# A change to a kernel

A Trainium2 kernel in raw Bass. Each change is traced through the code before it is run; then its result is given, and at the end why.

## The inputs

The reference program's inputs, by name, type and shape:

~~~text
x: float32 [4, 1024, 64, 64]
L0_conv_w1: float32 [256, 1024, 1, 1]
L0_conv_g1: float32 [256]
L0_conv_b1: float32 [256]
L0_conv_m1: float32 [256]
L0_conv_v1: float32 [256]
L0_conv_w_off: float32 [18, 256, 3, 3]
L0_conv_b_off: float32 [18]
L0_conv_w2: float32 [256, 256, 3, 3]
L0_conv_g2: float32 [256]
L0_conv_b2: float32 [256]
L0_conv_m2: float32 [256]
L0_conv_v2: float32 [256]
L0_conv_w3: float32 [1024, 256, 1, 1]
L0_conv_g3: float32 [1024]
L0_conv_b3: float32 [1024]
L0_conv_m3: float32 [1024]
L0_conv_v3: float32 [1024]
L1_conv_mask: float32 [1, 4, 8, 8]
L1_conv_w1: float32 [256, 256, 1, 1]
L1_conv_w2: float32 [256, 64, 3, 3]
L1_conv_w3: float32 [1024, 64, 1, 1]
~~~

## The kernel

This version passes the check below. Parts that the changes do not touch are left out, as marked.

~~~python
from contextlib import ExitStack
import numpy as np
import concourse.bass as bass
from concourse import mybir
ALU = mybir.AluOpType
ACT = mybir.ActivationFunctionType
F32 = mybir.dt.float32
F32R = mybir.dt.float32r
I32 = mybir.dt.int32
U32 = mybir.dt.uint32
P = 128
IMG = 64
ROWS = 8
PIX = ROWS * IMG
BPI = IMG // ROWS
TILES = PIX // P
CIN, CMID = 1024, 256
KC, MC = CIN // P, CMID // P
TAPS = 9
NOFF = 2 * TAPS
SPAN = IMG + 3
ENTRY = 4 * CMID
GS = 8
EPS = 1e-5
# ... lines 25 to 33 stand in the diff
    NB = x.shape[0]
    with ExitStack() as ctx:
        def sb(name, shape, dt=F32):
            return ctx.enter_context(nc.sbuf_tensor(name, shape, dt))
        def sem(name):
            return ctx.enter_context(nc.semaphore(name))
        tables = nc.dram_tensor("corner_tables", (2, SPAN, SPAN, ENTRY), F32).ap()
        samples_dram = nc.dram_tensor("samples_dram", (NB, P, 5 * TILES * TAPS), F32).ap()
        w1_sb = sb("w1_sb", [P, KC, CMID])
        w2_hi = sb("w2_hi", [P, MC, TAPS, CMID], F32R)
        w2_lo = sb("w2_lo", [P, MC, TAPS, CMID], F32R)
# ... lines 45 to 53 stand in the diff
        bn_shift = sb("bn_shift", [P, 12])
        const_sb = sb("const_sb", [P, P + TILES * NOFF + 3 * NB])
        ident = const_sb[:, 0:P]
        base0 = const_sb[:, P:P + TILES * NOFF].rearrange("p (t c) -> p t c", t=TILES)
        row0, entry0, inner = (const_sb[:, P + TILES * NOFF + i * NB:P + TILES * NOFF + (i + 1) * NB]
# ... lines 59 to 63 left out
        scratch = sb("scratch", [P, PIX])
# ... lines 65 to 70 left out
        bn_tmp = scratch[:, 0:36].rearrange("p (i c) -> p i c", i=3)
        samples = sb("samples", [P, 5 * TILES * TAPS])
        samples_in = sb("samples_in", [P, 2, 5 * TILES * TAPS])
        corners = sb("corners", [P, GS, ENTRY])
        val = sb("val", [P, 2, TILES, CMID])
        valT_hi = sb("valT_hi", [P, MC, PIX], F32R)
# ... lines 77 to 86 stand in the diff
                     (4, 12, val_chunks),
# ... lines 88 to 95 stand in the diff
        psD = [ctx.enter_context(nc.psum_tensor(f"psD{i}", [P, 512], F32)) for i in range(2)]
        psR = [ctx.enter_context(nc.psum_tensor(f"psR{i}", [P, 512], F32)) for i in range(2)]
# ... lines 98 to 103 stand in the diff
        consts_in = sem("consts_in")
        zero_steps = sem("zero_steps")
        zeroed = sem("zeroed")
        border_zero = sem("border_zero")
        table1_zero = sem("table1_zero")
        staged = sem("staged")
        weights_split = sem("weights_split")
# ... lines 111 to 137 left out
        mask_in = [sem(f"mask_in{i}") for i in range(2)]
        mask_ready = sem("mask_ready")
        conv3_done = sem("conv3_done")
        y_sum = sem("y_sum")
# ... lines 142 to 152 stand in the diff
        out_stored = [sem(f"out_stored{i}") for i in range(4)]
        def pipeline(eng, step):
            ranges = {"A": (0, NB), "next A": (0, NB - 1), "T": (LAG_T, NB + LAG_T), "B": (LAG_B, NB + LAG_B),
                      "C": (LAG_C, NB + LAG_C), "E": (LAG_E, NB + LAG_E),
                      "after T": (LAG_T + 1, NB + LAG_T + 1), "next B": (LAG_B, NB + LAG_B - 1)}
            peeled = {0, LAG_B - 2, LAG_B, LAG_E, NB - 2, NB, NB + LAG_B - 2, NB + LAG_B}
# ... lines 159 to 172 left out
        def each(f, *args):
            return [lambda a=a: f(a) for a in args]
        block = ctx.enter_context(nc.Block())
        @block.sync
        def _(sp):
            sp.dma_start(const_sb[:], consts).then_inc(consts_in, 16)
            sp.dma_start(bn_sb[:], bn).then_inc(consts_in, 16)
            sp.dma_start(boff_sb[:], boff.partition_broadcast(P)).then_inc(consts_in, 16)
            sp.dma_start(w1_sb[:], w1).then_inc(w1_in, 16)
# ... lines 182 to 184 left out
            def step(s, par, on, low):
# ... lines 186 to 200 left out
                if low == 0:
                    sp.dma_start(woff_sb[:], woff).then_inc(weights_in, 16)
                    sp.wait_ge(zeroed, 1)
                    for r in (0, SPAN - 2):
                        rows = tables[0, r:r + 2].rearrange("r c e -> (r c e)").rearrange("(p f) -> p f", p=P)
                        sp.dma_start(rows, zero[:, 0:2 * SPAN * ENTRY // P]).then_inc(border_zero, 16)
# ... lines 207 to 210 left out
                if "C" in on:
                    c = s - LAG_C
                    cpar = 1 - par
                    if low - LAG_C >= 2:
                        sp.wait_ge(gb_ready, 2 * (c - 1))
                        sp.sem_inc(sp_waits, 1)
                    sp.dma_start(mask_sb[:, cpar], maskb[c]).then_inc(mask_in[cpar], 16)
                    if low > LAG_C:
                        sp.wait_ge(y_sum, KC * c)
                        sp.sem_inc(sp_waits, 1)
                    for q in range(4):
                        if q == 2:
                            load_second_half(sp, s, on, low)
                        if low - LAG_C >= 2:
                            sp.wait_ge(out_stored[q], 16 * (c - 1))
                            sp.sem_inc(sp_waits, 1)
# ... lines 227 to 229 left out
                if "after T" in on:
                    t = s - LAG_T - 1
                    sp.wait_ge(coord, N_CRD * (t + 1))
                    sp.sem_inc(sp_waits, 1)
                    sp.dma_start(samples_dram[t], samples[:]).then_inc(samples_stored, 16)
                if "next B" in on:
                    load_samples(sp, s - LAG_B + 1, 1 - par, low > LAG_B)
                if "A" in on:
# ... lines 238 to 244 stand in the diff
                        sp.dma_start(cells[:, bass.ds((s - 1) * part, part)], zero[:, 0:part]
                                     ).then_inc(table1_zero, 16)
                    if LAG_B - 2 <= low < LAG_B:
                        sp.dma_start(cells[:, bass.ds(s * part, part)], zero[:, 0:part]).then_inc(table1_zero, 16)
                    if low == 1:
# ... lines 250 to 256 stand in the diff
                        sp.wait_ge(fma, N_FMA * (s - LAG_C + 1))
                        sp.sem_inc(sp_waits, 1)
# ... lines 259 to 273 stand in the diff
                    sp.sem_inc(sp_waits, 1)
                    sp.dma_start(x_sb[:], x[s, :, KC // 2:, :]).then_inc(x_in, 16)
            def load_samples(sp, h, hpar, again):
                if again:
                    sp.wait_ge(fma, N_FMA * (h - 1))
                    sp.sem_inc(sp_waits, 1)
                sp.wait_ge(samples_stored, 16 * (h + 1))
                sp.sem_inc(sp_waits, 1)
                sp.dma_start(samples_in[:, hpar], samples_dram[h]).then_inc(samples_loaded[hpar], 16)
            def store_pixels(sp, s, par):
                table = tables[(s // BPI) % 2]
                for half in range(2):
                    for dy in range(2):
                        rows = table[bass.ds((s % BPI) * ROWS + 2 + half - dy, ROWS)].rearrange(
                            "(t two) c e -> two c t e", two=2)[0]
                        for dx in range(2):
                            corner = 2 * dy + dx
                            sp.dma_start(rows[2 - dx:2 - dx + IMG, :, corner * CMID:(corner + 1) * CMID],
                                         pixels[64 * half:64 * half + 64]).then_inc(table_stored, 16)
            pipeline(sp, step)
            for q in range(4):
                sp.wait_ge(out_stored[q], 16 * NB)
            sp.wait_ge(table_stored, 128 * NB)
            sp.wait_ge(samples_stored, 16 * NB)
        @block.gpsimd
        def _(pool):
# ... lines 300 to 304 left out
            def step(s, par, on, low):
# ... lines 306 to 312 left out
                for k in range(TAPS):
                    for t in range(TILES):
                        slot = (4 * (TAPS * par + k) + t) % GS
# ... lines 316 to 325 left out
        def _(pe):
            def step(s, par, on, low):
                t, h, c, e = s - LAG_T, s - LAG_B, s - LAG_C, s - LAG_E
                odd = 1 - par
                def conv1(half, m, ahead=0, chunks=range(KC // 2)):
                    if ("next A" if ahead else "A") not in on:
                        return
                    b, blow, bpar = s + ahead, low + ahead, (par + ahead) % 2
                    if blow < LAG_B:
                        pe.wait_ge(x_early[bpar], 16 * (b // 2 + 1))
                    else:
                        pe.wait_ge(x_in, 32 * (b - LAG_B) + 16 * (half + 1))
                    if blow == 0 and half == 0 and m == 0:
                        pe.wait_ge(w1_in, 16)
                    if 1 <= blow <= LAG_B and half == 0:
                        pe.wait_ge(mid_ready, 2 * b - 1 + m)
                    if blow > LAG_B and half == 0:
                        if m == 0:
                            pe.wait_ge(offs_ready, 3 * (b - 1))
                        else:
                            pe.wait_ge(coord, N_CRD * (b - 2) + CRD_PSUM_READ)
                    for k in chunks:
                        mm = pe.matmul(psA[m][:], w1_sb[:, half * KC // 2 + k, m * P:(m + 1) * P],
                                       y[:, bpar, half * KC // 2 + k, :] if blow < LAG_B else x_sb[:, k, :],
                                       start=half == k == 0, stop=half == 1 and k == KC // 2 - 1)
                    if half == 1:
                        mm.then_inc(conv1_done, 1)
                    elif m == MC - 1:
                        mm.then_inc(conv1_half, 1)
                def turn_mid():
# ... lines 356 to 360 left out
                    for half in range(2):
                        for tt in range(2):
                            for m in range(MC):
                                tile = 2 * half + tt
                                mm = pe.transpose(small_banks(on)[0][half][:, (2 * tt + m) * P:(2 * tt + m + 1) * P],
                                                  mid[:, par, m, IMG + tile * P:IMG + (tile + 1) * P], ident)
                        mm.then_inc(turned, 1)
                def offconv(m):
                    if "T" not in on:
# ... lines 370 to 376 stand in the diff
                        elif low >= 2:
                            pe.wait_ge(offs_ready, 3 * t)
                    for ky in range(3):
                        mm = pe.matmul(small_banks(on)[1][0:96, :], woff_sb[:, m, ky, :],
                                       mid[:, odd, m, ky * IMG:ky * IMG + PIX],
                                       start=ky == m == 0, stop=ky == 2 and m == MC - 1)
                    if m == MC - 1:
                        mm.then_inc(offconv_done, 1)
                def turn_offs():
# ... lines 386 to 388 left out
                    if "B" in on:
                        pe.wait_ge(pixels_ready, 2 * s + 2 if "A" in on else 2 * NB)
                    elif low >= 2:
                        pe.wait_ge(coord, N_CRD * (t - 1) + CRD_PSUM_READ)
                    for tile in range(TILES):
                        mm = pe.transpose(small_banks(on)[2][:, tile * 96:(tile + 1) * 96],
                                          offs[:, 2 * tile:2 * tile + 2, :].rearrange("p r c -> p (r c)"),
                                          ident[0:96, 0:96])
                    mm.then_inc(offs_turned, 1)
                def turn_val(k):
# ... lines 399 to 404 left out
                    for m in range(MC):
                        if low > LAG_B or k >= 1:
                            pe.wait_ge(valT_rest, 2 * (TAPS * h + k - 1) + m + 1)
                        for tile in range(TILES):
                            mm = pe.transpose(psV[m][:, tile * P:(tile + 1) * P],
                                              val[:, (par + k) % 2, tile, m * P:(m + 1) * P], ident)
                        mm.then_inc(val_turned, 1)
                def tap(k):
                    if "B" not in on or k < 0:
                        return
                    if k == 0 and low == LAG_B:
                        pe.wait_ge(weights_split, N_SPLIT)
                    for m in range(MC):
                        pe.wait_ge(valT_ready, 2 * (TAPS * h + k) + m + 1)
                        pe.wait_ge(valT_rest, 2 * (TAPS * h + k) + m + 1)
                        for o in range(MC):
                            if k == m == 0 and low > LAG_B:
                                pe.wait_ge(deformed_ready, 2 * (h - 1) + o + 1)
                            first, last = k == m == 0, k == TAPS - 1 and m == MC - 1
                            chunk = slice(o * P, (o + 1) * P)
                            pe.matmul(psD[o][:], w2_hi[:, m, k, chunk], valT_hi[:, m, :], start=first, stop=False)
                            pe.matmul(psD[o][:], w2_lo[:, m, k, chunk], valT_hi[:, m, :], start=False, stop=False)
                            mm = pe.matmul(psD[o][:], w2_hi[:, m, k, chunk], valT_lo[:, m, :], start=False, stop=last)
                            if last:
                                mm.then_inc(deform_done, 1)
                    if k < TAPS - 1:
                        mm.then_inc(tap_done, 1)
                def conv3(m):
# ... lines 433 to 436 left out
                    if m >= 2:
                        pe.wait_ge(y_sum, KC * c + m - 1)
                    elif low > LAG_E:
                        pe.wait_ge(out_sum if "A" in on else out_ready, KC * e - 1 + m)
                    for k in range(MC):
# ... lines 442 to 489 stand in the diff
                    2: [lambda: conv1(1, 0), lambda: conv1(1, 1)],
# ... lines 491 to 509 stand in the diff
                if "B" not in on and "A" in on:
                    ahead = [lambda i=i: conv1(0, 0, ahead=1, chunks=range(2 * i, 2 * i + 2)) for i in range(2)]
                    beside = {0: [lambda: conv1(0, 1), lambda: conv1(1, 0), lambda: conv1(1, 1)] + (
                        ahead[:1] + [turn_mid] + each(offconv, 0, 1) + ahead[1:] + [turn_offs]
                        if low < LAG_B - 1 else [turn_mid] + each(offconv, 0, 1) + [turn_offs] + ahead)}
                for k in range(TAPS):
                    for f in beside.get(k, []):
                        f()
                    turn_val(k)
# ... lines 519 to 536 stand in the diff
        @block.scalar
        def _(act):
            def step(s, par, on, low):
                t, h, c, e = s - LAG_T, s - LAG_B, s - LAG_C, s - LAG_E
                odd = 1 - par
# ... lines 542 to 555 left out
                def pixels_copy(half):
                    if "A" not in on:
                        return
                    act.wait_ge(turned, 2 * s + half + 1)
                    if low >= 1:
                        act.wait_ge(table_stored, 128 * s)
                    nc.scalar.activation(pixels[:, 2 * half:2 * half + 2, :].rearrange("p t c -> p (t c)"),
                                         small_banks(on)[0][half][:], ACT.Copy).then_inc(pixels_ready, 1)
                def offs_copy():
# ... lines 565 to 578 left out
                def corner0(k):
# ... lines 580 to 584 left out
                    if fresh:
                        act.wait_ge(weights_split, N_SPLIT)
# ... lines 587 to 608 left out
                def deformed_relu(o):
# ... lines 610 to 612 left out
                    if low > LAG_B:
                        act.wait_ge(conv3_done, KC * h)
                    nc.scalar.activation(deformed[:, o, :], psD[o][:], ACT.Relu,
                                         bias=bn_shift[:, 2 + o:3 + o], scale=bn_scale[:, 2 + o:3 + o]
                                         ).then_inc(deformed_ready, 1)
                def y_relu(m):
                    if "C" not in on:
                        return
# ... lines 621 to 636 stand in the diff
                    act.wait_ge(out_sum if "A" in on else g3_done, KC * e + m + 1)
                    total = y[:, par, m, :] if "A" in on else psR[m % 2][:]
                    nc.scalar.activation(y[:, par, m, :], total, ACT.Relu).then_inc(out_ready, 1)
                    if m % 2 == 1:
                        act.wait_ge(out_ready, KC * e + m + 1)
# ... lines 642 to 646 left out
                if "A" in on:
                    before = {
                        1: each(y_relu, 0, 1, 2, 3),
                        2: each(mid_relu, 0, 1),
                        3: each(pixels_copy, 0, 1) + each(y_relu, 4, 5),
# ... lines 652 to 658 stand in the diff
                    after = {
                        0: each(y_relu, 0, 1),
# ... lines 661 to 668 stand in the diff
                for k in range(TAPS):
                    for f in before.get(k, []):
                        f()
                    valT_copy(k)
                    for f in after.get(k, []):
# ... lines 674 to 681 left out
        def _(dve):
            def step(s, par, on, low):
                t, h, c, e = s - LAG_T, s - LAG_B, s - LAG_C, s - LAG_E
                odd = 1 - par
                def halo_mid():
                    if "A" in on:
                        flag = inner[:, bass.ds(s, 1)]
                        dve.wait_ge(mid_ready, 2 * s + 2)
                        nc.vector.tensor_scalar(mid[:, odd, :, (ROWS + 1) * IMG:], mid[:, par, :, IMG:2 * IMG],
                                                flag, None, ALU.mult).then_inc(mid_halo, 1)
                        nc.vector.tensor_scalar(mid[:, par, :, 0:IMG], mid[:, odd, :, ROWS * IMG:(ROWS + 1) * IMG],
                                                flag, None, ALU.mult).then_inc(mid_halo, 1)
                    elif "T" in on:
                        nc.vector.memset(mid[:, odd, :, (ROWS + 1) * IMG:], 0.0).then_inc(mid_halo, 1)
# ... lines 696 to 700 left out
                        dve.wait_ge(coord, N_CRD * t + coord_done[0])
                v = nc.vector
                def positions():
                    if "T" not in on:
# ... lines 705 to 713 stand in the diff
                    link(v.tensor_tensor(pos[1], ps[:, 1], pos[0], ALU.add))
                    link(v.tensor_tensor(pos[0], ps[:, 2], pos[1], ALU.add), wait=False)
                    assert coord_done[0] == CRD_PSUM_READ
                def coordinates():
                    if "T" not in on:
# ... lines 719 to 731 left out
                    link(v.tensor_scalar(frac[0], frac[1], -1.0, 1.0, ALU.mult, ALU.add), wait=False)
# ... lines 733 to 736 left out
                    for corner in range(4):
                        dy, dx = corner // 2, corner % 2
                        link(v.tensor_tensor(
                            samples[:, corner * n:(corner + 1) * n].rearrange("p (t k) -> p t k", t=TILES),
                            yx(frac[dy], 0), yx(frac[dx], 1), ALU.mult), wait=False)
                    link(v.tensor_scalar(samples[:, 4 * n:].bitcast(I32), flat[:].rearrange("p t k -> p (t k)"),
                                         entry0[:, bass.ds(t, 1)], None, ALU.add), wait=False)
                    assert coord_done[0] == N_CRD
                def mask_expand():
                    if "C" not in on:
                        return
                    dve.wait_ge(mask_in[odd], 16 * (c // 2 + 1))
# ... lines 749 to 758 stand in the diff
                    dve.wait_ge(conv3_done, KC * c + m + 1)
# ... lines 760 to 827 stand in the diff
                    dve.wait_ge(g3_done, KC * e + m + 1)
                    nc.vector.tensor_tensor(y[:, par, m, :], psR[m % 2][:], y[:, par, m, :], ALU.add
                                            ).then_inc(out_sum, 1)
# ... lines 831 to 856 left out
                beside = {k: each(valT_low, *([k - 1] if k else [])) for k in range(TAPS)}
                c1, c2, c3 = ({k: [corner(k + 1, c)] for k in range(TAPS)} for c in (1, 2, 3))
                if "A" in on:
                    beside[0] += c1[0] + each(y_add, 0) + c2[0] + [mask_expand] + each(y_add, 1) + c3[0]
                else:
                    beside[0] += c1[0] + c2[0] + each(y_add, 0) + c3[0] + [mask_expand] + each(y_add, 1)
                beside[1] += c1[1] + c2[1] + each(y_add, 2) + c3[1] + each(y_add, 3)
                if "A" in on:
                    beside[2] += c1[2] + c2[2] + c3[2]
# ... lines 866 to 883 stand in the diff
                        interpolate(0, c)
                for k in range(TAPS):
                    for f in beside[k]:
                        f()
                if low <= 1:
                    pieces, loads, done = ((first_round, len(first_round), 0) if low == 0 else
                                           (second_round, len(w2_pieces) + 1, 2 * len(first_round)))
                    dve.wait_ge(staged, 16 * loads)
                    for i, j, piece in pieces:
                        nc.vector.tensor_copy(by_block(w2_hi[:])[:, i:j], piece).then_inc(weights_split, 1)
                    for n, (i, j, piece) in enumerate(pieces):
                        dve.wait_ge(weights_split, done + n + 1)
# ... lines 896 to 909 stand in the diff
            def link(instruction):
                link_bn[0] += 1
                instruction.then_inc(bn_steps, 1)
# ... lines 913 to 921 left out
def constants(NB):
    c = np.zeros((P, P + TILES * NOFF + 3 * NB), np.float32)
    c[:, 0:P] = np.eye(P)
    p, t, k = np.meshgrid(np.arange(P), np.arange(TILES), np.arange(TAPS), indexing="ij")
    b = np.stack([2 * t + p // IMG - 1 + k // 3, p % IMG - 1 + k % 3], axis=-1)
    c[:, P:P + TILES * NOFF] = b.reshape(P, TILES * NOFF)
    n = np.arange(NB)
    c[:, P + TILES * NOFF:] = np.concatenate([
        ROWS * (n % BPI), 2 * SPAN + 2 + SPAN * SPAN * (n // BPI % 2), n % BPI > 0]).astype(np.float32)
    return c
def kernel(**inputs):
    import concourse.bacc as bacc
    from concourse.bass_utils import run_bass_kernel_spmd
    a = {k: np.asarray(v) for k, v in inputs.items()}
    L0 = {k[8:]: v for k, v in a.items() if k.startswith("L0_conv_")}
    L1 = {k[8:]: v for k, v in a.items() if k.startswith("L1_conv_")}
    x = a["x"]
# ... lines 939 to 972 stand in the diff
~~~

## The check

Each version is built for the chip and then run in the instruction-level simulator with its race detector on. The run must end, and the outputs must be finite and agree with the reference within bounds. A version can fail by a data race, a semaphore race, a deadlock, NaN or inf, wrong values, a read of memory that it has not written, or a refusal by the build. The simulator fills memory that was never written with NaN and refuses most reads of bytes that still belong to an earlier tile.

## Change 1, to the kernel above

~~~diff
--- before.py
+++ after.py
@@ -25,9 +25,10 @@
 LAG_T, LAG_B, LAG_C, LAG_E = 1, BPI, BPI + 1, BPI + 2
 N_FMA = TAPS * TILES * 3
 N_HALO = 2
-N_D = 12
-D_MASKED = 6
-D_BOTTOM = 10
+N_D = 6
+D_MASKED = 4
+D_BOTTOM = 5
+CHUNKS = [0, 2, 1, 3, 4, 6, 5, 7]
 N_CRD = 19
 CRD_PSUM_READ = 3
 def build_program(nc, x, maskb, w1, w2, w3, woff, boff, bn, gw1, gw2, gw3, consts, out):
@@ -45,9 +46,8 @@
         w3_sb = sb("w3_sb", [P, MC, CIN])
         woff_sb = sb("woff_sb", [P, MC, 3, 96])
         gw1_sb = sb("gw1_sb", [P, KC, 64])
-        gw2_sb = sb("gw2_sb", [P, 4, 6, 64])
-        gw3_hi = sb("gw3_hi", [P, 4, 256], F32R)
-        gw3_lo = sb("gw3_lo", [P, 2, 256], F32R)
+        gw2_sb = sb("gw2_sb", [P, 2, TAPS, 64])
+        gw3_sb = sb("gw3_sb", [P, 2, 256])
         boff_sb = sb("boff_sb", [P, NOFF])
         bn_sb = sb("bn_sb", [P, 4, 12])
         bn_scale = sb("bn_scale", [P, 12])
@@ -77,10 +77,10 @@
         valT_lo = sb("valT_lo", [P, MC, PIX], F32R)
         deformed = sb("deformed", [P, MC, PIX])
         y = sb("y", [P, 2, KC, PIX])
-        mask_sb = sb("mask_sb", [P, 2, 2, 8])
-        maskx = sb("maskx", [P, 2, 2, IMG])
-        ga = sb("ga", [P, 2, 4, ROWS + 2, IMG + 2])
-        gb = sb("gb", [P, 4, PIX], F32R)
+        mask_sb = sb("mask_sb", [P, 2, 4, 8])
+        maskx = sb("maskx", [P, 2, 4, IMG])
+        ga = sb("ga", [P, 2, 2, ROWS + 2, IMG + 2])
+        gb = sb("gb", [P, 2, PIX])
         by_chunk = lambda a: a.rearrange("p (n c) -> p n c", c=CMID)
         val_chunks = by_chunk(val.ap().rearrange("p a t c -> p (a t c)"))
         w2_pieces = [(0, 4, by_chunk(x_sb[:, 2:4, :].rearrange("p k x -> p (k x)"))),
@@ -88,8 +88,7 @@
                      (12, 16, by_chunk(deformed.ap().rearrange("p o x -> p (o x)"))),
                      (16, 18, val_chunks[:, 0:2])]
         first_round, second_round = w2_pieces[:3], w2_pieces[3:]
-        gw3_sb = val_chunks[:, 2:6]
-        N_SPLIT = 2 * len(w2_pieces) + 3
+        N_SPLIT = 2 * len(w2_pieces)
         by_block = lambda a: a.rearrange("p m k c -> p (m k) c")
         psA = [ctx.enter_context(nc.psum_tensor(f"psA{i}", [P, 512], F32)) for i in range(2)]
         psV = [ctx.enter_context(nc.psum_tensor(f"psV{i}", [P, 512], F32)) for i in range(2)]
@@ -98,6 +97,7 @@
         def small_banks(on):
             return (psA, psA[0], psA[1]) if "B" in on or "A" not in on else (psV, psD[0], psD[1])
         pool_waits = sem("pool_waits")
+        pe_waits = sem("pe_waits")
         sp_waits = sem("sp_waits")
         w1_in = sem("w1_in")
         weights_in = sem("weights_in")
@@ -142,11 +142,8 @@
         y_ready = sem("y_ready")
         g1_done = sem("g1_done")
         ga_steps = sem("ga_steps")
-        ga_copied = sem("ga_copied")
         g2_done = sem("g2_done")
         gb_ready = sem("gb_ready")
-        gb_high = sem("gb_high")
-        gb_rest = sem("gb_rest")
         g3_done = sem("g3_done")
         out_sum = sem("out_sum")
         out_ready = sem("out_ready")
@@ -238,7 +235,7 @@
                     if low == 0:
                         for i, j, piece in first_round:
                             sp.dma_start(piece, by_block(w2)[:, i:j]).then_inc(staged, 16)
-                        for w_sb, w in ((w3_sb, w3), (gw1_sb, gw1), (gw2_sb, gw2)):
+                        for w_sb, w in ((w3_sb, w3), (gw1_sb, gw1), (gw2_sb, gw2), (gw3_sb, gw3)):
                             sp.dma_start(w_sb[:], w).then_inc(weights_in, 16)
                         sp.wait_ge(border_zero, 16 * 4)
                     if 1 <= low < LAG_B - 1:
@@ -250,7 +247,6 @@
                         sp.wait_ge(weights_split, 2 * len(first_round))
                         for i, j, piece in second_round:
                             sp.dma_start(piece, by_block(w2)[:, i:j]).then_inc(staged, 16)
-                        sp.dma_start(gw3_sb, gw3).then_inc(staged, 16)
                     if low == LAG_B:
                         sp.wait_ge(table1_zero, 16 * LAG_B)
                     if low >= LAG_C:
@@ -259,15 +255,6 @@
                     sp.wait_ge(pixels_ready, 2 * s + 2)
                     sp.sem_inc(sp_waits, 1)
                     store_pixels(sp, s, par)
-                if "C" in on:
-                    sp.wait_ge(ga_steps, N_D * (s - LAG_C) + D_MASKED)
-                    sp.sem_inc(sp_waits, 1)
-                    for own, other, g in ((0, 64, 0), (64, 0, 1)):
-                        src, dst = (ga[q:q + 64, 1 - par].rearrange("p (pair g) r x -> p g pair (r x)", g=2)[:, g]
-                                    for q in (own, other))
-                        row = IMG + 2
-                        sp.dma_start(dst[:, :, 0:ROWS * row], src[:, :, row:(ROWS + 1) * row]
-                                     ).then_inc(ga_copied, 16)
             def load_second_half(sp, s, on, low):
                 if "A" in on and low >= LAG_B:
                     sp.wait_ge(conv1_half, s + 1)
@@ -370,7 +357,7 @@
                         return
                     if m == 0:
                         if low == 1:
-                            pe.wait_ge(weights_in, 16 * 4)
+                            pe.wait_ge(weights_in, 16 * 5)
                         pe.wait_ge(mid_halo, N_HALO * s + 2 if "A" in on else N_HALO * NB + 1)
                         if "B" in on:
                             pe.wait_ge(pixels_ready, 2 * s + 1 if "A" in on else 2 * NB)
@@ -442,48 +429,53 @@
                         mm = pe.matmul(psR[m % 2][:], w3_sb[:, k, m * P:(m + 1) * P], deformed[:, k, :],
                                        start=k == 0, stop=k == MC - 1)
                     mm.then_inc(conv3_done, 1)
-                def gconv1(pair):
+                def gconv1(slot):
                     if "C" not in on:
                         return
-                    pe.wait_ge(y_ready, KC * c + 4 * (pair + 1))
-                    pe.wait_ge(y_sum, KC * c + 7 + pair)
+                    pe.wait_ge(y_ready, KC * c + 7 + slot)
+                    pe.wait_ge(y_sum, KC * c + 7 + slot)
                     for k in range(2):
-                        for g in range(2):
-                            chunk = 4 * pair + 2 * g + k
-                            mm = pe.matmul(psR[pair][64 * g:64 * g + 64, :], gw1_sb[:, chunk, :],
+                        for half in range(2):
+                            chunk = 4 * half + 2 * k + slot
+                            mm = pe.matmul(psR[slot][64 * half:64 * half + 64, :], gw1_sb[:, chunk, :],
                                            y[:, odd, chunk, :], start=k == 0, stop=k == 1)
                     mm.then_inc(g1_done, 1)
-                def gconv2(pair):
+                def gconv2(taps):
                     if "E" not in on:
                         return
-                    pe.wait_ge(ga_copied, 32 * (e + 1))
-                    pe.wait_ge(ga_steps, N_D * (e + 1) + D_BOTTOM if "C" in on else N_D * NB + 4)
-                    if "C" not in on:
-                        pe.wait_ge(out_ready, KC * e)
-                    for j in range(6):
-                        row = 0 if j < 3 else 2
-                        for g in range(2):
-                            mm = pe.matmul(psR[pair][64 * g:64 * g + 64, :], gw2_sb[:, 2 * pair + g, j, :],
-                                           ga[:, par, 2 * pair + g, row:row + ROWS, j % 3:j % 3 + IMG],
-                                           start=j == 0, stop=j == 5)
-                    mm.then_inc(g2_done, 1)
-                def gconv3(m):
+                    if taps[0] == 0:
+                        pe.wait_ge(ga_steps, N_D * (e + 1) + D_BOTTOM if "C" in on else N_D * NB + 1)
+                        if "C" not in on:
+                            pe.wait_ge(out_ready, KC * e)
+                        pe.sem_inc(pe_waits, 1)
+                    for j in taps:
+                        ky, kx = j // 3, j % 3
+                        for half in range(2):
+                            rows = slice(64 * half, 64 * half + 64)
+                            for slot in range(2):
+                                mm = pe.matmul(psR[half][64 * slot:64 * slot + 64, :], gw2_sb[rows, slot, j, :],
+                                               ga[rows, par, slot, ky:ky + ROWS, kx:kx + IMG],
+                                               start=j == 0, stop=j == TAPS - 1)
+                            if j == TAPS - 1:
+                                mm.then_inc(g2_done, 1)
+                def gconv3(i):
                     if "E" not in on:
                         return
-                    pair, g, half = m // 4, m // 2 % 2, m % 2
-                    pe.wait_ge(gb_rest, 4 * e + 2 * (pair + 1))
-                    if m == 1:
+                    bank, chunk = i // 2, slice(i % 2 * P, (i % 2 + 1) * P)
+                    if i == 0:
                         pe.wait_ge(gb_ready, 2 * (e + 1))
-                    if m >= 2:
-                        pe.wait_ge(out_sum if "A" in on else out_ready, KC * e + m - 1)
-                    own, chunk = slice(64 * g, 64 * g + 64), slice(half * P, (half + 1) * P)
-                    pe.matmul(psR[m % 2][:], gw3_hi[:, 2 * pair + g, chunk], gb[:, 2 * pair + g, :],
-                              start=True, stop=False)
-                    mm = pe.matmul(psR[m % 2][:], gw3_lo[own, pair, chunk], gb[own, 2 * pair + g, :],
-                                   start=False, stop="A" in on)
+                    else:
+                        pe.wait_ge(out_sum if "A" in on else out_ready, KC * e + 2 * i)
+                    for half in range(2):
+                        rows = slice(64 * half, 64 * half + 64)
+                        mm = pe.matmul(psR[half][:], gw3_sb[rows, bank, chunk], gb[rows, bank, :],
+                                       start=True, stop="A" in on)
+                        if "A" in on:
+                            mm.then_inc(g3_done, 1)
                     if "A" not in on:
-                        mm = pe.matmul(psR[m % 2][:], ident, y[:, par, m, :], start=False, stop=True)
-                    mm.then_inc(g3_done, 1)
+                        for half in range(2):
+                            pe.matmul(psR[half][:], ident, y[:, par, 2 * i + half, :], start=False, stop=True
+                                      ).then_inc(g3_done, 1)
                 beside = {
                     0: [lambda: conv1(0, 1)] + each(conv3, 0, 1),
                     1: each(conv3, 2, 3),
@@ -491,19 +483,19 @@
                     3: [turn_mid] + each(conv3, 4, 5),
                     4: each(conv3, 6, 7) + each(offconv, 0),
                     5: each(gconv1, 0, 1) + each(offconv, 1),
-                    6: each(gconv2, 0),
-                    7: each(gconv2, 1) + [turn_offs],
-                    8: each(gconv3, 0, 1) + [lambda: conv1(0, 0, ahead=1, chunks=[0])],
+                    6: each(gconv2, range(0, 5)),
+                    7: each(gconv2, range(5, TAPS)) + [turn_offs],
+                    8: each(gconv3, 0) + [lambda: conv1(0, 0, ahead=1, chunks=[0])],
                 } if "A" in on else {
                     0: each(conv3, 0, 1),
                     1: each(conv3, 2, 3),
                     2: each(conv3, 4, 5),
                     3: each(conv3, 6, 7),
                     4: each(gconv1, 0, 1) + each(offconv, 0),
-                    5: each(gconv2, 0) + each(offconv, 1),
-                    6: each(gconv2, 1),
-                    7: each(gconv3, 0, 1) + [turn_offs],
-                    8: each(gconv3, 2, 3),
+                    5: each(gconv2, range(0, 5)) + each(offconv, 1),
+                    6: each(gconv2, range(5, TAPS)),
+                    7: each(gconv3, 0) + [turn_offs],
+                    8: each(gconv3, 1),
                 }
                 if low == 0:
                     conv1(0, 0)
@@ -519,18 +511,14 @@
                     tap(k - 1)
                 if "A" in on and "B" in on:
                     conv1(0, 0, ahead=1, chunks=range(1, KC // 2 - 1))
+                    gconv3(1)
+                    tap(TAPS - 1)
                     gconv3(2)
-                    gconv3(3)
-                    tap(TAPS - 1)
-                    gconv3(4)
-                    gconv3(5)
                     conv1(0, 0, ahead=1, chunks=[KC // 2 - 1])
                 elif "A" not in on:
-                    gconv3(4)
-                    gconv3(5)
+                    gconv3(2)
                     tap(TAPS - 1)
-                gconv3(6)
-                gconv3(7)
+                gconv3(3)
             pe.wait_ge(consts_in, 48)
             pe.wait_ge(zeroed, 1)
             pipeline(pe, step)
@@ -621,16 +609,6 @@
                     act.wait_ge(y_sum, KC * c + m + 1)
                     nc.scalar.activation(y[:, odd, m, :], y[:, odd, m, :], ACT.Relu,
                                          bias=bn_shift[:, 4 + m:5 + m]).then_inc(y_ready, 1)
-                def gb_hi(pair):
-                    if "E" not in on:
-                        return
-                    act.wait_ge(gb_ready, 2 * e + pair + 1)
-                    if low > LAG_E:
-                        act.wait_ge(g3_done, KC * e)
-                    for g in range(2):
-                        own = slice(64 * g, 64 * g + 64)
-                        nc.scalar.activation(gb[own, 2 * pair + g, :], scratch[own, :], ACT.Copy
-                                             ).then_inc(gb_high, 1)
                 def out_relu(m):
                     if "E" not in on:
                         return
@@ -652,7 +630,7 @@
                         4: each(y_relu, 6, 7),
                         5: [offs_copy],
                     }
-                    after = {6: each(gb_hi, 0), 7: each(gb_hi, 1)}
+                    after = {}
                     last = each(out_relu, 0, 1, 2, 3, 4) + each(deformed_relu, 0, 1) + each(out_relu, 5, 6, 7)
                 else:
                     before = {7: each(out_relu, 0, 1), 8: each(out_relu, 2, 3)}
@@ -661,8 +639,7 @@
                         1: each(y_relu, 2, 3),
                         2: each(y_relu, 4, 5),
                         3: each(y_relu, 6, 7),
-                        5: [offs_copy] + each(gb_hi, 0),
-                        6: each(gb_hi, 1),
+                        5: [offs_copy],
                         8: each(out_relu, 4, 5),
                     }
                     last = each(deformed_relu, 0, 1) + each(out_relu, 6, 7)
@@ -705,9 +682,7 @@
                         return
                     ps = small_banks(on)[2][:, 0:96 * TILES].rearrange("p (t k c) -> p k t c", k=3, t=TILES)[:, :, :, 0:NOFF]
                     dve.wait_ge(offs_turned, t + 1)
-                    if "E" in on:
-                        dve.wait_ge(gb_rest, 4 * (e + 1))
-                    elif "C" in on:
+                    if "C" in on:
                         dve.wait_ge(ga_steps, N_D * c + D_MASKED)
                     link(v.tensor_tensor(pos[0], ps[:, 0],
                                          boff_sb[:].unsqueeze(1).to_broadcast([P, TILES, NOFF]), ALU.add))
@@ -749,10 +724,10 @@
                     if low >= LAG_C + 2:
                         dve.wait_ge(gb_ready, 2 * (c - 1))
                     nc.vector.tensor_copy(maskx[:, odd].rearrange("p g (b w) -> p g b w", b=8),
-                                          mask_sb[:, odd].unsqueeze(3).to_broadcast([P, 2, 8, 8])
+                                          mask_sb[:, odd].unsqueeze(3).to_broadcast([P, 4, 8, 8])
                                           ).then_inc(mask_ready, 1)
-                def mask_rows(parity, pair):
-                    return maskx[:, parity, pair:pair + 1, :].to_broadcast([P, ROWS, IMG])
+                def mask_rows(parity, which):
+                    return maskx[:, parity, which:which + 1, :].to_broadcast([P, ROWS, IMG])
                 def y_add(m):
                     if "C" not in on:
                         return
@@ -760,68 +735,43 @@
                     dve.wait_ge(y_in[m // 2], 16 * (c + 1))
                     nc.vector.scalar_tensor_tensor(y[:, odd, m, :], psR[m % 2][:], bn_scale[:, 4 + m:5 + m],
                                                    y[:, odd, m, :], ALU.mult, ALU.add).then_inc(y_sum, 1)
-                def ga_mask(pair):
+                def ga_mask(slot):
                     if "C" not in on:
                         return
-                    dve.wait_ge(g1_done, 2 * c + pair + 1)
+                    dve.wait_ge(g1_done, 2 * c + slot + 1)
                     dve.wait_ge(mask_ready, c + 1)
                     if low >= LAG_C + 2:
                         dve.wait_ge(g2_done, 2 * (c - 1))
                     rows = lambda a: a.rearrange("p (r x) -> p r x", r=ROWS)
-                    if pair == 0:
+                    if slot == 0:
                         dve.wait_ge(coord, N_CRD * t if "T" in on else N_CRD * NB)
-                        if low > LAG_E:
-                            dve.wait_ge(gb_rest, 4 * e)
                     else:
-                        dve.wait_ge(ga_steps, N_D * c + 3)
-                    nc.vector.tensor_tensor(rows(scratch[:]), rows(psR[pair][:]),
-                                            mask_rows(odd, pair), ALU.mult).then_inc(ga_steps, 1)
-                    dve.wait_ge(ga_steps, N_D * c + 3 * pair + 1)
-                    for g in range(2):
-                        q = slice(64 * g, 64 * g + 64)
-                        nc.vector.scalar_tensor_tensor(
-                            ga[q, odd, 2 * pair + g, 1:ROWS + 1, 1:IMG + 1], rows(scratch[q, :]), 0.0,
-                            mask_rows(odd, pair)[q], ALU.max, ALU.mult).then_inc(ga_steps, 1)
+                        dve.wait_ge(ga_steps, N_D * c + 2)
+                    nc.vector.tensor_tensor(rows(scratch[:]), rows(psR[slot][:]),
+                                            mask_rows(odd, slot), ALU.mult).then_inc(ga_steps, 1)
+                    dve.wait_ge(ga_steps, N_D * c + 2 * slot + 1)
+                    nc.vector.scalar_tensor_tensor(
+                        ga[:, odd, slot, 1:ROWS + 1, 1:IMG + 1], rows(scratch[:]), 0.0,
+                        mask_rows(odd, slot), ALU.max, ALU.mult).then_inc(ga_steps, 1)
                 def halo_ga():
                     if "C" in on:
+                        flag = inner[:, bass.ds(c, 1)]
                         dve.wait_ge(ga_steps, N_D * c + D_MASKED)
-                    for g in range(2):
-                        own, other = (ga[q:q + 64].rearrange("p a (pair g) r x -> p a g r pair x", g=2)[:, :, g]
-                                      for q in (64 * g, 64 - 64 * g))
-                        for below in (own[:, par, ROWS + 1], other[:, par, ROWS]):
-                            if "C" in on:
-                                nc.vector.tensor_scalar(below, own[:, odd, 1], inner[64 * g:64 * g + 64, bass.ds(c, 1)],
-                                                        None, ALU.mult).then_inc(ga_steps, 1)
-                            elif "E" in on:
-                                nc.vector.memset(below, 0.0).then_inc(ga_steps, 1)
-                    for g in range(2):
-                        own = ga[64 * g:64 * g + 64].rearrange("p a (pair g) r x -> p a g r pair x", g=2)[:, :, g]
-                        if "C" in on:
-                            nc.vector.tensor_scalar(own[:, odd, 0], own[:, par, ROWS],
-                                                    inner[64 * g:64 * g + 64, bass.ds(c, 1)],
-                                                    None, ALU.mult).then_inc(ga_steps, 1)
-                def gb_mask(pair):
+                        nc.vector.tensor_scalar(ga[:, par, :, ROWS + 1], ga[:, odd, :, 1], flag, None, ALU.mult
+                                                ).then_inc(ga_steps, 1)
+                        nc.vector.tensor_scalar(ga[:, odd, :, 0], ga[:, par, :, ROWS], flag, None, ALU.mult
+                                                ).then_inc(ga_steps, 1)
+                    elif "E" in on:
+                        nc.vector.memset(ga[:, par, :, ROWS + 1], 0.0).then_inc(ga_steps, 1)
+                def gb_mask(bank):
                     if "E" not in on:
                         return
-                    dve.wait_ge(g2_done, 2 * e + pair + 1)
-                    if pair == 1:
-                        dve.wait_ge(gb_rest, 4 * e + 2)
-                    elif "C" in on:
-                        dve.wait_ge(ga_steps, N_D * (e + 1) + D_MASKED)
-                    else:
-                        dve.wait_ge(gb_rest, 4 * e)
+                    dve.wait_ge(g2_done, 2 * e + bank + 1)
+                    if low > LAG_E:
+                        dve.wait_ge(g3_done, KC * e)
                     rows = lambda a: a.rearrange("p (r x) -> p r x", r=ROWS)
-                    nc.vector.scalar_tensor_tensor(rows(scratch[:]), rows(psR[pair][:]), 0.0,
-                                                   mask_rows(par, pair), ALU.max, ALU.mult).then_inc(gb_ready, 1)
-                def gb_lo(pair):
-                    if "E" not in on:
-                        return
-                    for g in range(2):
-                        own, other = slice(64 * g, 64 * g + 64), slice(64 - 64 * g, 128 - 64 * g)
-                        dve.wait_ge(gb_high, 4 * e + 2 * pair + g + 1)
-                        nc.vector.tensor_tensor(gb[other, 2 * pair + g, :], scratch[own, :],
-                                                gb[own, 2 * pair + g, :].bitcast(F32), ALU.subtract
-                                                ).then_inc(gb_rest, 1)
+                    nc.vector.scalar_tensor_tensor(rows(gb[:, bank, :]), rows(psR[bank][:]), 0.0,
+                                                   mask_rows(par, 2 + bank), ALU.max, ALU.mult).then_inc(gb_ready, 1)
                 def out_add(m):
                     if "E" not in on or "A" not in on:
                         return
@@ -866,18 +816,18 @@
                     beside[3] += c1[3] + [halo_mid] + c2[3] + each(y_add, 4) + c3[3] + each(y_add, 5)
                     beside[4] += c1[4] + each(y_add, 6) + c2[4] + each(y_add, 7) + c3[4]
                     beside[5] += each(ga_mask, 0, 1) + [halo_ga] + c1[5] + c2[5] + c3[5]
-                    beside[6] += c1[6] + c2[6] + c3[6] + each(gb_mask, 0)
-                    beside[7] += each(gb_lo, 0) + c1[7] + c2[7] + each(gb_mask, 1) + c3[7]
-                    beside[8] += each(gb_lo, 1) + each(out_add, 0, 1) + [positions] + c1[8] + each(
+                    beside[6] += c1[6] + c2[6] + c3[6]
+                    beside[7] += c1[7] + c2[7] + each(gb_mask, 0, 1) + c3[7]
+                    beside[8] += each(out_add, 0, 1) + [positions] + c1[8] + each(
                         valT_low, 8) + each(out_add, 2, 3) + c2[8] + each(
                         out_add, 4, 5) + c3[8] + each(out_add, 6, 7) + [coordinates]
                 else:
                     beside[2] += c1[2] + each(y_add, 4) + c2[2] + each(y_add, 5) + c3[2]
                     beside[3] += c1[3] + [halo_mid] + each(y_add, 6, 7) + c2[3] + c3[3]
                     beside[4] += each(ga_mask, 0, 1) + [halo_ga] + c1[4] + c2[4] + c3[4]
-                    beside[5] += c1[5] + c2[5] + each(gb_mask, 0) + c3[5]
-                    beside[6] += each(gb_lo, 0) + c1[6] + c2[6] + each(gb_mask, 1) + c3[6]
-                    beside[7] += each(gb_lo, 1) + c1[7] + c2[7] + c3[7] + [positions]
+                    beside[5] += c1[5] + c2[5] + c3[5]
+                    beside[6] += c1[6] + c2[6] + each(gb_mask, 0, 1) + c3[6]
+                    beside[7] += c1[7] + c2[7] + c3[7] + [positions]
                     beside[8] += c1[8] + c2[8] + each(valT_low, 8) + c3[8] + [coordinates]
                 if low == LAG_B:
                     for c in range(1, 4):
@@ -896,14 +846,6 @@
                         nc.vector.tensor_tensor(by_block(w2_lo[:])[:, i:j], piece,
                                                 by_block(w2_hi[:])[:, i:j].bitcast(F32), ALU.subtract
                                                 ).then_inc(weights_split, 1)
-                if low == 1:
-                    nc.vector.tensor_copy(gw3_hi[:], gw3_sb).then_inc(weights_split, 1)
-                    dve.wait_ge(weights_split, N_SPLIT - 2)
-                    for g in range(2):
-                        own = slice(64 * g, 64 * g + 64)
-                        of_group = lambda a: a[own].rearrange("p (pair g) c -> p g pair c", g=2)[:, g]
-                        nc.vector.tensor_tensor(gw3_lo[own], of_group(gw3_sb), of_group(gw3_hi[:].bitcast(F32)),
-                                                ALU.subtract).then_inc(weights_split, 1)
             dve.wait_ge(consts_in, 48)
             v = nc.vector
             link_bn = [0]
@@ -939,34 +881,29 @@
     N = x.shape[0]
     NB = N * BPI
     T = lambda v, *d: np.ascontiguousarray(v.transpose(*d))
-    xb = T(x.reshape(N, KC, P, BPI, PIX), 0, 3, 2, 1, 4).reshape(NB, P, KC, PIX)
-    w1 = T(L0["w1"].reshape(CMID, KC, P), 2, 1, 0)
+    xb = T(x.reshape(N, KC, P, BPI, PIX)[:, CHUNKS], 0, 3, 2, 1, 4).reshape(NB, P, KC, PIX)
+    w1 = T(L0["w1"].reshape(CMID, KC, P)[:, CHUNKS], 2, 1, 0)
     w2 = T(L0["w2"].reshape(CMID, MC, P, TAPS), 2, 1, 3, 0)
-    w3 = T(L0["w3"].reshape(CIN, MC, P), 2, 1, 0)
+    w3 = T(L0["w3"].reshape(KC, P, MC, P)[CHUNKS].reshape(CIN, MC, P), 2, 1, 0)
     woff = np.zeros((P, MC, 3, 3, 32), np.float32)
     woff[..., 0:NOFF] = L0["w_off"].reshape(NOFF, MC, P, 3, 3).transpose(2, 1, 3, 4, 0)
     chunks = lambda v: v.reshape(-1, P).T
-    bn = np.stack([np.concatenate([chunks(L0[f"{n}{i}"]) for i in (1, 2, 3)], axis=1) for n in "gbmv"], axis=1)
-    gw1 = T(L1["w1"].reshape(4, 64, 2, P), 3, 0, 2, 1).reshape(P, KC, 64)
-    gw2 = np.zeros((2, 64, 4, 2, 3, 64), np.float32)
-    w = L1["w2"].reshape(4, 64, 64, 3, 3)
-    for g in range(4):
-        own = g % 2
-        gw2[own, :, g, 0] = w[g, :, :, 0].transpose(1, 2, 0)
-        gw2[1 - own, :, g, 0] = w[g, :, :, 1].transpose(1, 2, 0)
-        gw2[own, :, g, 1] = w[g, :, :, 2].transpose(1, 2, 0)
-    gw3 = T(L1["w3"].reshape(4, 256, 64), 2, 0, 1)
-    gw3 = np.concatenate([gw3, gw3])
-    m = L1["mask"].reshape(2, 2, BPI, 8).transpose(2, 1, 0, 3)
-    maskb = np.ascontiguousarray(np.broadcast_to(m[None, :, :, None], (N, BPI, 2, 64, 2, 8))).reshape(NB, P, 2, 8)
+    bn = np.stack([np.concatenate([chunks(L0[f"{n}1"]), chunks(L0[f"{n}2"]), chunks(L0[f"{n}3"])[:, CHUNKS]], axis=1)
+                   for n in "gbmv"], axis=1)
+    gw1 = np.ascontiguousarray(T(L1["w1"].reshape(4, 64, 2, P), 3, 0, 2, 1).reshape(P, KC, 64)[:, CHUNKS])
+    gw2 = T(L1["w2"].reshape(2, 2, 64, 64, TAPS), 0, 3, 1, 4, 2).reshape(P, 2, TAPS, 64)
+    gw3 = T(L1["w3"].reshape(2, 2, 256, 64), 1, 3, 0, 2).reshape(P, 2, 256)
+    m = L1["mask"].reshape(2, 2, BPI, 8)
+    m = np.concatenate([m.transpose(2, 0, 1, 3), m.transpose(2, 1, 0, 3)], axis=2)
+    maskb = np.ascontiguousarray(np.broadcast_to(m[None, :, :, None], (N, BPI, 2, 64, 4, 8))).reshape(NB, P, 4, 8)
     host = {"x": xb, "maskb": maskb, "w1": w1, "w2": w2, "w3": w3, "woff": woff.reshape(P, MC, 3, 96),
             "boff": L0["b_off"], "bn": np.ascontiguousarray(bn), "gw1": gw1,
-            "gw2": gw2.reshape(P, 4, 6, 64), "gw3": gw3, "consts": constants(NB)}
+            "gw2": gw2, "gw3": gw3, "consts": constants(NB)}
     nc = bacc.Bacc("TRN2", target_bir_lowering=False, num_devices=1)
     args = {k: nc.dram_tensor(f"in_{k}", v.shape, mybir.dt.from_np(v.dtype), kind="ExternalInput").ap()
             for k, v in host.items()}
     out = nc.dram_tensor("out", xb.shape, F32, kind="ExternalOutput").ap()
     build_program(nc, **args, out=out)
     r = run_bass_kernel_spmd(nc, [{f"in_{k}": v for k, v in host.items()}], core_ids=[0])
-    y = np.asarray(r.results[0]["out"]).reshape(N, BPI, P, KC, PIX)
+    y = np.asarray(r.results[0]["out"]).reshape(N, BPI, P, KC, PIX)[:, :, :, np.argsort(CHUNKS)]
     return T(y, 0, 3, 2, 1, 4).reshape(x.shape)
~~~

### Trace

1. The diff, hunk by hunk.
 - Constants: `N_D` 12→6, `D_MASKED` 4, `D_BOTTOM` 5, new `CHUNKS`.
 - Buffers: `gw2_sb` [P,2,9,64]; one F32 `gw3_sb` replaces `gw3_hi`/`gw3_lo`; `mask_sb` and `maskx` get four entries; `ga` two slots; `gb` F32 with two banks.
 - The `gw3_sb` view of `val_chunks` goes; `N_SPLIT = 2 * len(w2_pieces)`.
 - Semaphores: `pe_waits` added; `ga_copied`, `gb_high`, `gb_rest` removed.
 - sync: `gw3` moves from `staged` (step 1) to `weights_in` (step 0); the `ga` copy DMAs go.
 - tensor: `weights_in` wait 64→80; `gconv1`, `gconv2`, `gconv3` rewritten; schedules changed.
 - scalar: `gb_hi` gone.
 - vector: `positions` wait, `mask_expand`, `ga_mask`, `halo_ga`, `gb_mask` changed; `gb_lo`, the `gw3` split and their slots gone.
 - Host: channel order, weights, mask.

2. Space. Per partition, `gw2_sb` goes from 6144 to 4608 bytes, `gw3` from 6144 to 2048, `ga` from 21120 to 10560 and `gb` from 8192 to 4096. The mask buffers grow by about 1.1 KiB. The total shrinks, so no sum is needed.

3. Channel order. Does `gconv1` gather the right group? Chunk `4*half + 2*k + slot` for half 0, slot 0 is positions 0 and 2, which hold original chunks 0 and 1 (group 0). Slot 1 takes positions 1 and 3, originals 2 and 3 (group 1). Half 1 gives groups 2 and 3. So `ga[half, slot]` is group 2·half+slot. `gconv2` puts it in `psR[half][64*slot:]`, and `gb` therefore holds group 2·bank+partition half. `gconv3(i)` yields original chunk 4·(i//2)+2·half+i%2: for i=1 it gives 1 and 3, and `CHUNKS[2:4]` is 1, 3; for i=2 it gives 4 and 6, matching positions 4 and 5. The host transposes of `gw2`, `gw3` and the two mask halves use these same indices. `np.argsort(CHUNKS)` undoes the order at the end.

4. `gconv1` waits. Slot 0 reads chunks 0, 2, 4, 6, so needs seven ReLUs; `y_ready` is awaited at KC·c+7. `psR[0]` was last read by `y_add(6)`, the seventh `y_sum`. Slot 1 uses 8 for both. These counts suffice.

5. `ga_steps`. For c=0: `ga_mask(0)` makes steps 1, 2; slot 1 waits 2 then makes 3, 4; `halo_ga` waits 4 and makes 5, 6. For c=1 the range is 7..12. `gconv2(0)` at c=1 waits 6·1+5=11, which covers the bottom halo and also step 6, the top halo of block 0. The last E step has no C: one memset gives 6·NB+1, the awaited value. Reuse of `ga` by block c waits `g2_done` 2(c−1), raised twice per block.

6. Do two row tiles meet in one PSUM bank? The Trainium skill (PSUM page) states that different row tiles must not access one bank at once. In `gconv2` rows of `half` write only `psR[half]`, and the two slots are different 64-partition column ranges. The same holds for the first matmuls of `gconv3`. The later `ident` matmul uses all rows of the same bank; the skill says that TensorE matmuls start and complete in program order, and the `ident` matmul needs the whole array. The accumulation group that stays open between `gconv2(range(0, 5))` and `gconv2(range(5, TAPS))` sees no other `psR` write between those slots.

7. `gconv3` and `gb`. `g3_done` rises by 2 for each i, 8 per block, with A on or off. `out_add(m)` waits 8e+m+1 and reads `psR[m % 2]`, the bank of `half = m % 2`. `gconv3(i)` waits `out_sum` at 8e+2i, so both banks are free. `gb_mask` waits `g3_done` at 8e before overwriting `gb`. Scratch is no longer written by `gb_mask`, so `positions` needs only `D_MASKED`, which marks the last scratch read by `ga_mask`.

8. Weights. `weights_in` gets `woff` plus `w3`, `gw1`, `gw2`, `gw3`: five DMAs, 80, equal to `pe.wait_ge(weights_in, 16 * 5)`. The buffer `gw3_sb` is thus written before `offconv` of step 1 and long before `gconv3`.

9. `staged` is the other side of that move. Who increments it now? Step 0: `for i, j, piece in first_round` issues three DMAs, from `w2_pieces[:3]`. At `low == 1`: `for i, j, piece in second_round` issues the remainder. The pieces cover blocks 0–4, 4–12, 12–16 and 16–18, four in all, so `second_round` has one. Total after both: (3+1)·16 = 64. The deleted line `sp.dma_start(gw3_sb, gw3).then_inc(staged, 16)` had brought it to 80.

10. Who waits on it? The vector code has `(second_round, len(w2_pieces) + 1, 2 * len(first_round))` as `pieces, loads, done`, then `dve.wait_ge(staged, 16 * loads)`. In step 0, `loads` is 3 and the wait is 48, which is met. At `low == 1`, `loads` is 4+1=5 and the wait is 80. Is that line altered? One hunk ends at old line 883 and the next begins at 896; this line lies between them and keeps its `+ 1`. Before the change the sum was 3+1+1=5, equal to the constant, so the printed increments accounted for all five with none hidden. Afterwards only 64 can arrive.

11. Could a later trip supply the missing 16? The DMAs sit under `low == 0` and `low == 1`, like the vector wait. The omitted body of `pipeline` decides the segments, but "after T" starts at 2, and the old counts and `N_SPLIT` fit only a single trip with `low == 1`. The vector queue therefore stops at the end of step 1. Then `weights_split` stays at 6 of `N_SPLIT` = 8; `pe.wait_ge(weights_split, N_SPLIT)` and the scalar wait of the same value never pass, and vector work for step 2, such as `halo_mid`, is never issued.

12. Forecast. The regrouped arithmetic, banks and halo counts hold as traced. The stale `+ 1` is met on every schedule in step 1, before any of the rewritten group convolutions run. No illegal operand was found that would make the build refuse first. A deadlock is expected, with the vector engine waiting for `staged` to reach 80 while it rests at 64.

Verdict before the run: it deadlocks (chance of passing: 3 in 100).

### Result

The version deadlocked.

~~~text
DeadlockException: Deadlock detected!
simulate(): machine quiescent with 7 timeline(s) still parked — deadlock:
  The program has branches, so an instruction said to be still to come may never run.
  Core 0: DVE is stuck at I-13568 (TensorCopy, kernel.py:843): staged (Sem110) is 64 and must be >= 80. Everything found on this core that adds to it has run; SP I-87 (DMACopy, kernel.py:249) is the last in program order.
  Core 0: PE is stuck at I-20127 (FusedRegOps, just before kernel.py:367): mid_halo (Sem120) is 4 and must be >= 6. DVE I-13583 (TensorScalarPtr, kernel.py:667) would add 1, but comes 6 instructions after I-13568, where DVE is stuck; 24 more instructions would add to it.
  Core 0: SP is stuck at I-208 (EventSemaphore, just before kernel.py:231): coord (Sem127) is 19 and must be >= 38. DVE I-13592 (TensorTensor, kernel.py:687) would add 1, but comes 8 instructions after I-13568, where DVE is stuck; 246 more instructions would add to it.
  Core 0: ACT is stuck at I-10173 (EventSemaphore, just before kernel.py:563): offconv_done (Sem124) is 1 and must be >= 2. PE I-4201 (Matmult, kernel.py:367) would add 1, but comes 6 instructions after I-20127, where PE is stuck; 12 more instructions would add to it.
  Core 0: PL is stuck at I-1154 (EventSemaphore, just before kernel.py:307): samples_loaded0 (Sem129) is 0 and must be >= 16. SP I-321 (DMACopy, kernel.py:269) would add 16, but comes 56 instructions after I-208, where SP is stuck; 6 more instructions would add to it.
~~~

## Trying a fix

Steps 9 to 11 found this fault. DVE is stuck at I-13568 because `staged` (Sem110) rests at 64 and must be >= 80: four loads add 16 each, while `len(w2_pieces) + 1` still counts the moved `gw3` load. The waits of PE, SP, ACT and PL follow from it.

~~~diff
--- before.py
+++ after.py
@@ -838,5 +838,5 @@
                 if low <= 1:
                     pieces, loads, done = ((first_round, len(first_round), 0) if low == 0 else
-                                           (second_round, len(w2_pieces) + 1, 2 * len(first_round)))
+                                           (second_round, len(w2_pieces), 2 * len(first_round)))
                     dve.wait_ge(staged, 16 * loads)
                     for i, j, piece in pieces:
~~~

With `loads` equal to 4, the wait becomes 64, exactly what the three first loads and the one second load supply. The two splits of that piece then raise `weights_split` from 6 to 8, which is `N_SPLIT`. The rewritten group convolutions run for the first time, so a hidden ordering or layout fault could appear there or in left-out lines. Their printed counts, bank reuse and channel indices agree, so passing is likely. Chance of passing: 88 in 100.

The patched version passed the check.

The run confirms that a wait at 64 lets the kernel finish with outputs within bounds; the patched version was not run on a chip. The patch cures the fault: `loads` again counts exactly the staged loads, no order is added, and no part of the change is given up. The regrouped convolutions passed together with the rest of the change, so none of its hunks is proven alone.

## Why change 1 failed

A wait must not exceed the sum of the increments that can reach its semaphore. This rule comes from the code and is confirmed by the message. Before the change, the `gw3` load itself raised `staged`, so the constant added to `len(w2_pieces)` was backed by a real fifth load. A chip would hang as well (not run): the code has no further increment, and the Trainium skill's debugging page lists unsatisfiable semaphore waits as a cause of hangs.

The trace in hindsight. The forecast was right. Steps 9 and 10 decided it, and step 11's recount of `weights_split` also holds.

Step 7 is false where it says "`gconv3(i)` waits `out_sum` at 8e+2i": at i = 0 the code waits for `gb_ready` at 2(e + 1), and for i ≥ 1 with A off it waits for `out_ready`.

Step 11 rested on the left-out body of `pipeline` for a single trip at `low == 1`; the message, which finds no adder left, settles that. The patched version settles steps 3 to 8 only as far as the simulator's check goes.

To carry over. When a change moves a load from one semaphore to another, recount the waits on both, including totals computed from list lengths with a constant added for the moved load, in lines the diff leaves alone.
